# A change to a kernel

A Trainium2 kernel in raw Bass. Each change is traced through the code before it is run; then its result is given, and at the end why.

## The inputs

The reference program's inputs, by name, type and shape:

~~~text
x: float32 [16, 512, 128]
adj: int32 [16, 512, 512]
L0_gnn_W: float32 [128, 128]
L0_gnn_a_1: float32 [128, 1]
L0_gnn_a_2: float32 [128, 1]
L0_gnn_a_12: float32 [128, 128]
L0_gnn_W_1: float32 [128, 128]
L0_gnn_W_2: float32 [128, 128]
L0_ffn_gate_w: float32 [128, 16]
L0_ffn_gate_b: float32 [16]
L0_ffn_w1: float32 [16, 128, 256]
L0_ffn_b1: float32 [16, 256]
L0_ffn_w2: float32 [16, 256, 128]
L0_ffn_b2: float32 [16, 128]
L0_ffn_gamma: float32 [128]
L0_ffn_beta: float32 [128]
~~~

## The kernel

This version passes the check below. Parts that the changes do not touch are left out, as marked.

~~~python
from contextlib import ExitStack
import concourse.bass as bass
from concourse import mybir
F32 = mybir.dt.float32
BF16 = mybir.dt.bfloat16
I32 = mybir.dt.int32
U32 = mybir.dt.uint32
ALU = mybir.AluOpType
ACT = mybir.ActivationFunctionType
AX_X = mybir.AxisListType.X
P = 128
ALPHA = 0.2
NEG_INF = -9e15
EPS = 1e-5
FAR = 1 << 20
def graph_attention_and_routed_experts(nc, x, adj, W, a_1, a_2, a_12, W_1, W_2, gate_w, gate_b, w1, b1, w2, b2,
                                       gamma, beta, out):
    G, N, D = x.shape
    TPG = N // P
    TILES = G * TPG
    TOK = G * N
    E, _, F = w1.shape
    FC = F // P
    K = 2
    assert D == P and N == 512 and FC == 2 and E == 16
    META = 2
    ROW = D + META
    BIN = TOK + P
    PAD_ROW = E * BIN
    TU = 16
    XS = 16
    WS = 12
    NB = 8
    XT = TOK * K // P + E
    XC = 2
    XB = 8
    XP = XT // XC
    assert XT % TU == 0
    TURNS = XT // TU
    assert 2 * (TURNS - 1) == G
    YB = 4
    OB = 4
    VB = 4
    RB = 4
    bins = nc.dram_tensor("expert_bins", (PAD_ROW + P, ROW), F32, kind="Internal").ap()
    results = nc.dram_tensor("expert_results", (TOK * K, D), F32, kind="Internal").ap()
    with ExitStack() as ctx:
        def sb(name, shape, dt=F32):
            return ctx.enter_context(nc.sbuf_tensor(name, shape, dt))
        def sem(name):
            return ctx.enter_context(nc.semaphore(name))
        bank = [ctx.enter_context(nc.psum_tensor(f"bank{i}", [P, 512], F32)) for i in range(8)]
# ... lines 53 to 59 left out
        ones = sb("ones", [P, P])
# ... lines 61 to 66 left out
        WT = sb("WT", [P, D])
# ... lines 68 to 78 left out
        b1_cols = sb("b1_cols", [P, E * FC])
        b2_all = sb("b2_all", [P, E * D])
        gamma_all = sb("gamma_all", [P, D])
        beta_all = sb("beta_all", [P, D])
        x_sb = sb("x_sb", [P, TILES, D])
        token2 = sb("token2", [P, K, TILES], U32)
        row_min = sb("row_min", [P, TPG])
        row_sum = sb("row_sum", [P, TILES])
        gap = sb("gap", [P, TPG])
        gate_exp = sb("gate_exp", [P, TPG])
        gate_sum = sb("gate_sum", [P, TPG])
        with ExitStack() as graph_only:
            adj_sb = graph_only.enter_context(nc.sbuf_tensor("adj_sb", [P, TPG, N], I32))
            no_edge = graph_only.enter_context(nc.sbuf_tensor("no_edge", [P, TPG, N], BF16))
            relu4 = graph_only.enter_context(nc.sbuf_tensor("relu4", [P, 2, N], F32))
            prob = graph_only.enter_context(nc.sbuf_tensor("prob", [P, TPG, N], F32))
        yy = sb("yy", [P, YB, TPG, K * D])
        outn = sb("outn", [P, OB, TPG, D])
        feat = sb("feat", [P, TPG, D])
        featT = sb("featT", [P, 2, N])
        qT = sb("qT", [P, 2, N])
        vh = sb("vh", [P, 2, TPG, 2 * D])
        probT = sb("probT", [P, 2, N])
        z = sb("z", [P, TPG, D])
        z_exp = sb("z_exp", [P, TPG, D])
        rinv = sb("rinv", [P, TPG])
# ... lines 105 to 109 left out
        row_out = sb("row_out", [P, RB, K, TPG, ROW])
# ... lines 111 to 124 left out
        PADC = 8
# ... lines 126 to 152 left out
        s_pow = [sem("feat_rstd_step"), sem("row_rstd_step")]
        s_feat, s_x2n = sem("feat_made"), sem("rows_made")
        s_ft, s_ft_sb = sem("featT_done"), sem("featT_copied")
        s_qt, s_qt_sb = sem("qT_done"), sem("qT_copied")
        s_logit, s_fshift = sem("logits_done"), sem("feat_shift_made")
        s_hv, s_hv_sb = sem("vh_done"), sem("vh_copied")
        s_s, s_relu, s_em, s_exp = sem("scores_done"), sem("relu_made"), sem("masked_logits_made"), sem("prob_made")
        s_pt, s_pte, s_pto = sem("probT_done"), sem("probT_even_copied"), sem("probT_odd_copied")
        s_pv, s_z, s_e = sem("pv_done"), sem("z_made"), sem("elu_exp_made")
        s_zs = sem("z_steps")
        s_x2t, s_x2t_sb = sem("x2T_done"), sem("x2T_copied")
        s_gate = sem("gate_steps")
        s_member, s_rank, s_slot = sem("member_made"), sem("rank_done"), sem("slots_made")
        s_bin = [sem(f"rows_in_bins_{r}") for r in range(RB)]
        s_tab, s_tab_done, s_pad = sem("table_steps"), sem("table_made"), sem("padding_written")
        s_diag, s_spread = sem("table_diagonals_made"), sem("table_spread")
        s_padrow = sem("pad_tile_written")
        s_xg = [sem(f"tokens_loaded_{u}") for u in range(XS)]
        s_tx, s_xgt = sem("xgT_done"), sem("xgT_copied")
        s_mm1, s_hr = sem("hidden_done"), sem("hidden_relu_made")
        s_w1 = [sem(f"expert_w1_loaded_{u}") for u in range(WS)]
        s_mm2, s_y = sem("expert_out_done"), sem("expert_out_made")
        s_sc = [sem(f"results_scattered_{u}") for u in range(XS)]
        s_gap, s_gexp, s_biased = sem("gap_made"), sem("gate_exp_made"), sem("bias_added")
        s_yy = [sem(f"results_loaded_{u}") for u in range(YB)]
        s_fvar = sem("final_var_made")
        s_sum, s_fs, s_beta = sem("tokens_summed"), sem("final_stats"), sem("beta_added")
        s_shift = sem("final_shift_made")
        s_fg, s_fmv, s_frs, s_fn, s_fo = sem("gamma_used"), sem("final_var"), sem("final_rstd"), sem("final_normed"), sem("final_made")
        s_out = sem("out_stored")
        s_settled = {name: sem(f"waited_{name}") for name in ("Pool", "DVE")}
        def wait_for(eng, s, value):
            if not isinstance(value, int) or value > 0:
                eng.wait_ge(s, value)
        def settle(eng):
            eng.sem_inc(s_settled[eng.engine.name], 1)
        def tiles_of(array, k):
            return array[:, k * TPG:(k + 1) * TPG] if isinstance(k, int) else array[:, bass.ds(k * TPG, TPG)]
        def xg_of(k):
            return x_sb[:, k * TPG:(k + 1) * TPG, :] if isinstance(k, int) else x_sb[:, bass.ds(k * TPG, TPG), :]
        res_v = results.rearrange("(g i p k) d -> g p i (k d)", g=G, p=P, k=K)
        def load_results(eng, g):
            eng.dma_start(yy[:, g % YB, :, :], res_v[g]).then_inc(s_yy[g % YB], 16)
        def tile_at(array, k, i):
            t = k * TPG + i
            return array[:, bass.ds(t, 1)] if not isinstance(t, int) else array[:, t:t + 1]
        class Steps:
            def __init__(self, eng, s, turn, each, done=0):
                self.eng, self.s, self.turn, self.each, self.n = eng, s, turn, each, done
            def did(self, ins):
                ins.then_inc(self.s, 1)
                self.n += 1
            def wait(self):
                self.eng.wait_ge(self.s, self.turn * self.each + self.n)
            def end(self):
                assert self.n == self.each, (self.n, self.each)
        def turns(body, after=3):
            for k in range(-2, G + after):
                body(k, k % 2, k // 2)
        def has(k, back):
            return not isinstance(k, int) or 0 <= k - back < G
        named = [0]
        def int_registers(eng, table, at, n, high):
            named[0] += 1
            regs = [eng.alloc_register(f"{table.name}_{named[0]}_{i}") for i in range(n)]
            eng.reg_load(regs, table[0:1, bass.ds(at, n)] if not isinstance(at, int) else table[0:1, at:at + n])
            out = [nc.s_assert_within(eng.snap(r), 0, high, skip_runtime_bounds_check_because="made from counts")
                   for r in regs]
            return out, regs
        class TileNumbers:
            def __init__(self, eng, table, high):
                self.eng, self.table, self.high = eng, table, high
                self.held = {}
            def fetch(self, k):
                if k >= TURNS or k in self.held:
                    return
                old = self.held.pop(k - 2, None)
                if old is not None:
                    for r in old[1]:
                        self.eng.free_register(r)
                self.held[k] = int_registers(self.eng, self.table, k * TU, TU, self.high)
            def of(self, t):
                self.fetch(t // TU)
                return self.held[t // TU][0][t % TU]
            def ahead(self, t):
                if t % TU == TU // 2:
                    self.fetch(t // TU + 1)
        LAG = 3
        def xT_of(t):
            return bank[t % NB][:, 0:P]
        def hidden_of(t, c):
            return bank[t % NB][:, (1 + c) * P:(2 + c) * P]
        def out_psum(t):
            return bank[t % NB][:, 3 * P:3 * P + D]
        def free_registers(eng, regs):
            for r in regs:
                eng.free_register(r)
        LATE = 5
        GATE_STEPS, SLOT_STEPS = 3, 3
        def bin_wait(eng, g):
            if g >= 0:
                eng.wait_ge(s_bin[g % RB], 16 * K * TPG * (g // RB + 1))
        block = ctx.enter_context(nc.Block())
        @block.sync
        def _(sp):
            x_v = x.rearrange("g (i p) d -> g p i d", p=P)
            adj_v = adj.rearrange("g (i p) j -> g p i j", p=P)
            def bcast(v, n):
                return v.rearrange("(a n) -> a n", a=1).to_broadcast((P, n))
            def load_x(g):
                sp.dma_start(xg_of(g), x_v[g]).then_inc(s_x[g % 3], 16)
            def load_adj(g):
                wait_for(sp, s_mask, g)
                sp.dma_start(adj_sb[:, :, :], adj_v[g]).then_inc(s_adj, 16)
# ... lines 267 to 292 left out
            for e in range(E // 2):
                sp.dma_start(bins[bass.ds(at[e], P), :], pad_rows[:, :]).then_inc(s_pad, 16)
            free_registers(sp, regs)
            sp.wait_ge(s_tab_done, 1)
            starts = TileNumbers(sp, first_row_i, PAD_ROW)
            experts = TileNumbers(sp, expert_i, E - 1)
            def load_w1(t):
                e = experts.of(t)
                wait_for(sp, s_mm1, t - WS + 1)
                sp.dma_start(w1_cur[:, t % WS, :], w1[bass.ds(e, 1)].rearrange("a p f -> p (a f)")).then_inc(s_w1[t % WS], 16)
            for t in range(WS):
                load_w1(t)
            starts.fetch(0)
            sp.wait_ge(s_pad, 16 * E)
            for g in range(G - RB, G):
                bin_wait(sp, g)
            for t in range(XT):
                row = starts.of(t)
                wait_for(sp, s_sc[t % XS], 16 * (t // XS))
                sp.dma_start(xg[:, t % XS, :], bins[bass.ds(row, P), :]).then_inc(s_xg[t % XS], 16)
                if t >= WS:
                    load_w1(t)
                starts.ahead(t)
                experts.ahead(t)
            for u in range(XS):
                sp.wait_ge(s_sc[u], 16 * (XT // XS))
            out_v = out.rearrange("g (i p) d -> g p i d", p=P)
            for g in range(YB):
# ... lines 321 to 333 left out
        def _(pool):
# ... lines 335 to 357 left out
            def rstds(o, n, made, done):
                pool.wait_ge(made, n)
                settle(pool)
                nc.gpsimd.tensor_scalar(var_eps[:, o:o + TPG], mv[:, o:o + TPG, 1:2].rearrange("p a b -> p (a b)"), EPS,
                                        None, ALU.add).then_inc(s_pow[o // TPG], 1)
                pool.wait_ge(s_pow[o // TPG], n)
                if o == 0:
                    wait_for(pool, s_feat, n - 1)
                nc.gpsimd.tensor_tensor(rstd[:, o:o + TPG], var_eps[:, o:o + TPG], half[:, o:o + TPG],
                                        ALU.pow).then_inc(done, 1)
            def scatter_row(g, i, j):
                r = g % RB
                nc.gpsimd.indirect_dma_start(bins, bass.IndirectOffsetOnAxis(ap=slots[:, r, i, j:j + 1], axis=0),
                                             row_out[:, r, j, i, :], None).then_inc(s_bin[r], 16)
            def after_masked(k, i):
                if has(k, 0):
                    pool.wait_ge(s_em, k * TPG + i + 1)
            def after_prob(k, n):
                if has(k, 0):
                    pool.wait_ge(s_exp, k * TPG + n)
            def body(k, b, h):
                if has(k, 4):
                    pool.wait_ge(s_slot, k - 3)
                    pool.wait_ge(s_row_out, k - 3)
                    settle(pool)
                    scatter_row(k - 4, 0, 0)
                    after_masked(k, 0)
                    scatter_row(k - 4, 0, 1)
                    after_prob(k, 1)
                    scatter_row(k - 4, 1, 0)
                    after_masked(k, 1)
                    scatter_row(k - 4, 1, 1)
                if has(k, -2):
                    rstds(0, k + 3, s_mv1, s_rs1)
                if has(k, 4):
                    scatter_row(k - 4, 2, 0)
                if has(k, 2):
                    rstds(TPG, k - 1, s_mv2, s_rs2)
                if has(k, 4):
                    after_masked(k, 2)
                    scatter_row(k - 4, 2, 1)
                    after_masked(k, 3)
                    scatter_row(k - 4, 3, 0)
                    after_prob(k, 3)
                    scatter_row(k - 4, 3, 1)
            turns(body, 4)
            def scatter_results(t):
                pool.wait_ge(s_y, t + 1)
                nc.gpsimd.indirect_dma_start(results, bass.IndirectOffsetOnAxis(ap=xg[:, t % XS, D:D + 1].bitcast(U32), axis=0),
                                             y[:, t % XS, :], None, bounds_check=TOK * K - 1,
                                             oob_is_err=False).then_inc(s_sc[t % XS], 16)
            for t in range(XT):
                scatter_results(t)
            def final_power(g):
                pool.wait_ge(s_fvar, g + 1)
                nc.gpsimd.tensor_tensor(final_rstd[:, g % VB, :], final_var[:, g % VB, :], half[:, 0:TPG], ALU.pow).then_inc(s_frs, 1)
            def gamma_product(g):
                pool.wait_ge(s_fn, g + 1)
                nc.gpsimd.tensor_tensor(outn[:, g % OB, :, :], outn[:, g % OB, :, :],
                                        gamma_all[:, :].rearrange("p (a d) -> p a d", a=1).to_broadcast((P, TPG, D)),
                                        ALU.mult).then_inc(s_fg, 1)
# ... lines 419 to 427 left out
        def _(act):
# ... lines 429 to 433 left out
            def copied(ins):
                ins.then_inc(s_wt_sb, 1)
# ... lines 436 to 441 left out
            copied(nc.scalar.copy(u2[:, :], bank[1][:, D + 1:D + 2]))
            def pt_copy(g, i):
                n = g * TPG + i
                act.wait_ge(s_pt, n + 1)
                wait_for(act, s_pv, n - 1)
                nc.scalar.copy(probT[:, i % 2, :], bank[2 + i % 2][:, :]).then_inc(s_pto if i % 2 else s_pte, 1)
            def relu(k, i):
                act.wait_ge(s_s, k * TPG + i + 1)
                nc.scalar.activation(relu4[:, i % 2, :], bank[i % 2][:, :], ACT.Relu, scale=4.0).then_inc(s_relu, 1)
            def exps(k, i):
                act.wait_ge(s_em, k * TPG + i + 1)
                nc.scalar.activation(prob[:, i, :], prob[:, i, :], ACT.Exp, bias=row_min[:, i:i + 1], scale=-1.0,
                                     accum_out=tile_at(row_sum, k, i)).then_inc(s_exp, 1)
            def elu_exp(g):
                act.wait_ge(s_z, g + 1)
                nc.scalar.activation(z_exp[:, :, :], z[:, :, :], ACT.Exp).then_inc(s_e, 1)
            def rows_copy(g):
                act.wait_ge(s_x2t, g + 1)
                nc.scalar.copy(x2T[:, :], bank[7][:, :]).then_inc(s_x2t_sb, 1)
            def products_copy(k, b):
                for pair in range(2):
                    act.wait_ge(s_hv, 2 * k + pair + 1)
                    if pair == 0:
                        wait_for(act, s_z, k - 1)
                    nc.scalar.copy(vh[:, b, 2 * pair:2 * pair + 2, :].rearrange("p a b -> p (a b)"),
                                   bank[4 + pair][:, :]).then_inc(s_hv_sb, 1)
            def features_copy(g, b):
                act.wait_ge(s_ft, g + 1)
                nc.scalar.activation(featT[:, b, :], bank[4][:, :], ACT.Identity, bias=ones[:, 0:1]).then_inc(s_ft_sb, 1)
            def queries_copy(g, b):
                act.wait_ge(s_qt, g + 1)
                if g == 0:
                    act.wait_ge(s_u1, 2)
                nc.scalar.activation(qT[:, b, :], bank[5][:, :], ACT.Identity, bias=u1[:, :]).then_inc(s_qt_sb, 1)
            def rows_out(g):
                act.wait_ge(s_x2n, g + 1)
                nc.scalar.copy(row_out[:, g % RB, 1, :, 0:D], row_out[:, g % RB, 0, :, 0:D]).then_inc(s_row_out, 1)
            def features(g):
                act.wait_ge(s_fshift, g + 1)
                wait_for(act, s_ft, g)
                for c in range(TPG):
                    last = nc.scalar.activation(feat[:, c, :], x_sb[:, g * TPG + c, :], ACT.Identity,
                                                bias=feat_shift[:, c:c + 1], scale=rstd[:, c:c + 1])
                last.then_inc(s_feat, 1)
            def gate_exps(g):
                act.wait_ge(s_gap, g + 1)
                wait_for(act, s_slot, g)
                nc.scalar.activation(gate_exp[:, :], gap[:, :], ACT.Exp).then_inc(s_gexp, 1)
            def body(k, b, h):
                if has(k, 0):
                    relu(k, 0)
                if has(k, 1):
                    pt_copy(k - 1, 0)
                if has(k, 0):
                    relu(k, 1)
                    exps(k, 0)
                if has(k, 3):
                    rows_copy(k - 3)
                if has(k, 1):
                    pt_copy(k - 1, 1)
                if has(k, 0):
                    products_copy(k, b)
                if has(k, 1):
                    pt_copy(k - 1, 2)
                if has(k, 2):
                    elu_exp(k - 2)
                if has(k, 0):
                    exps(k, 1)
                    relu(k, 2)
                if k == 0:
                    features(1)
                if has(k, -1):
                    features_copy(k + 1, 1 - b)
                if has(k, 3):
                    rows_out(k - 3)
                    gate_exps(k - 3)
                if has(k, 0):
                    relu(k, 3)
                    exps(k, 3)
                if has(k, -1):
                    queries_copy(k + 1, 1 - b)
                if has(k, 0):
                    exps(k, 2)
                if has(k, -2) and k != -1:
                    features(k + 2)
            turns(body)
            act.wait_ge(s_tab, 1)
            at, regs = int_registers(act, base_i, E // 2, E // 2, PAD_ROW)
            for e in range(E // 2):
                act.dma_start(bins[bass.ds(at[e], P), :], pad_rows[:, :]).then_inc(s_pad, 16)
            free_registers(act, regs)
            act.wait_ge(s_tab_done, 1)
# ... lines 534 to 536 left out
            def x_copy(t):
                act.wait_ge(s_tx, t + 1)
                wait_for(act, s_mm1, t - NB + 1)
                nc.scalar.copy(xgT[:, t % NB, :], xT_of(t)).then_inc(s_xgt, 1)
            def hidden_relu(t):
                e = experts.of(t)
                act.wait_ge(s_mm1, t + 1)
                wait_for(act, s_mm2, t - NB + 1)
                for c in range(FC):
                    r = nc.scalar.activation(hidT[:, t % NB, c * P:(c + 1) * P], hidden_of(t, c), ACT.Relu,
                                             bias=b1_cols[:, bass.ds(e * FC + c, 1)])
                r.then_inc(s_hr, 1)
# ... lines 549 to 554 left out
            def normalise(g):
                act.wait_ge(s_shift, g + 1)
                wait_for(act, s_fo, g - OB + 1)
                for i in range(TPG):
                    r = nc.scalar.activation(outn[:, g % OB, i, :], bank[4 + g % 4][:, i * P:(i + 1) * P], ACT.Identity,
                                             bias=shift[:, g % VB, i:i + 1], scale=final_rstd[:, g % VB, i:i + 1])
                r.then_inc(s_fn, 1)
# ... lines 562 to 564 left out
        def _(pe):
# ... lines 566 to 578 left out
            pe.wait_ge(s_wt_sb, 5)
            mm(bank[1][:, 2 * D:2 * D + 1], ones[:, :], u1[:, :], start=True, stop=True).then_inc(s_wt, 1)
            pe.wait_ge(s_M, 3)
            mm(bank[0][:, 0:1], M_sb[:, :], ones[:, 0:1], start=True, stop=True).then_inc(s_wt, 1)
            def prob_transposes(g, i):
                pe.wait_ge(s_exp, g * TPG + i + 1)
                wait_for(pe, s_pto if i % 2 else s_pte, g * 2 + i // 2)
                for c in range(TPG):
                    last = nc.tensor.transpose(bank[2 + i % 2][:, c * P:(c + 1) * P], prob[:, i, c * P:(c + 1) * P],
                                               ident[:, :])
                last.then_inc(s_pt, 1)
            def scores(k, b, i):
                if i == 0:
                    pe.wait_ge(s_mask, k + 1)
                    pe.wait_ge(s_qt_sb, k + 1)
                wait_for(pe, s_em, k * TPG + i - 1)
                mm(bank[i % 2][:, :], ident_bf[:, :], no_edge[:, i, :], start=True, stop=False)
                mm(bank[i % 2][:, :], qT[:, b, i * P:(i + 1) * P], featT[:, b, :], start=False, stop=True).then_inc(s_s, 1)
            def values(g, b, i):
                if i == 0:
                    wait_for(pe, s_z, g)
                    pe.wait_ge(s_hv_sb, 2 * g + 2)
                pe.wait_ge(s_pto if i % 2 else s_pte, g * 2 + i // 2 + 1)
                for c in range(TPG):
                    last = mm(bank[6][:, i * P:(i + 1) * P], probT[:, i % 2, c * P:(c + 1) * P], vh[:, b, c, 0:D],
                              start=(c == 0), stop=(c == TPG - 1))
                last.then_inc(s_pv, 1)
            def ranks(g):
                pe.wait_ge(s_member, g + 1)
                for a in range(TPG + 1):
                    o = bank[7][:, E * (a + 1):E * (a + 2)]
                    for c in range(a):
                        last = mm(o, ones_bf[:, :], member[:, c, :], start=(c == 0), stop=(a == TPG and c == a - 1))
                    if a < TPG:
                        last = mm(o, before_bf[:, :], member[:, a, :], start=(a == 0), stop=True)
                last.then_inc(s_rank, 1)
            def features_products(k, b):
                pe.wait_ge(s_ft_sb, k + 1)
                pe.wait_ge(s_qt_sb, k + 1)
                if k == 0:
                    pe.wait_ge(s_W21, 1)
                for i in range(TPG):
                    last = mm(bank[4 + i // 2][:, (i % 2) * 2 * D:(i % 2 + 1) * 2 * D],
                              featT[:, b, i * P:(i + 1) * P], W21[:, :], start=True, stop=True)
                    if i % 2:
                        last.then_inc(s_hv, 1)
            def rows_transposes(g):
                pe.wait_ge(s_x2n, g + 1)
                wait_for(pe, s_slot, g)
                for c in range(TPG):
                    last = nc.tensor.transpose(bank[7][:, c * P:(c + 1) * P], row_out[:, g % RB, 0, c, 0:D], ident[:, :])
                last.then_inc(s_x2t, 1)
            def logits(g):
                pe.wait_ge(s_x2t_sb, g + 1)
                if g == 0:
                    pe.wait_ge(s_gate_w, 16 * 2)
                for c in range(TPG):
                    last = mm(bank[7][:, E * (c + 1):E * (c + 2)], x2T[:, c * P:(c + 1) * P], gate_sb[:, :],
                              start=True, stop=True)
                last.then_inc(s_logit, 1)
            def features_transposes(g):
                pe.wait_ge(s_feat, g + 1)
                wait_for(pe, s_hv_sb, 2 * g - 1)
                for i in range(TPG):
                    last = nc.tensor.transpose(bank[4][:, i * P:(i + 1) * P], feat[:, i, :], ident[:, :])
                last.then_inc(s_ft, 1)
            def queries(g, b):
                pe.wait_ge(s_ft_sb, g + 1)
                wait_for(pe, s_hv_sb, 2 * g)
                mm(bank[5][:, :], M_sb[:, :], featT[:, b, :], start=True, stop=True).then_inc(s_qt, 1)
            def body(k, b, h):
                if has(k, 1):
                    prob_transposes(k - 1, 0)
                if has(k, 0):
                    scores(k, b, 0)
                if has(k, 1):
                    prob_transposes(k - 1, 1)
                if has(k, 0):
                    scores(k, b, 1)
                if has(k, 3):
                    rows_transposes(k - 3)
                if has(k, 0):
                    features_products(k, b)
                if has(k, 3):
                    logits(k - 3)
                if has(k, 1):
                    prob_transposes(k - 1, 2)
                    prob_transposes(k - 1, 3)
                    values(k - 1, 1 - b, 0)
                if has(k, 0):
                    scores(k, b, 2)
                if has(k, -1):
                    features_transposes(k + 1)
                if has(k, 3):
                    ranks(k - 3)
                if has(k, 0):
                    scores(k, b, 3)
                if has(k, 1):
                    values(k - 1, 1 - b, 1)
                if has(k, -1):
                    queries(k + 1, 1 - b)
                if has(k, 1):
                    values(k - 1, 1 - b, 2)
                    values(k - 1, 1 - b, 3)
# ... lines 683 to 692 left out
            def x_transpose(t):
                pe.wait_ge(s_xg[t % XS], 16 * (t // XS + 1))
                wait_for(pe, s_biased, t - NB + 1)
                nc.tensor.transpose(xT_of(t), xg[:, t % XS, 0:D], ident[:, :]).then_inc(s_tx, 1)
            def first(t):
                pe.wait_ge(s_xgt, t + 1)
                pe.wait_ge(s_w1[t % WS], 16 * (t // WS + 1))
                for c in range(FC):
                    m1 = mm(hidden_of(t, c), w1_cur[:, t % WS, c * P:(c + 1) * P], xgT[:, t % NB, :], start=True, stop=True)
                m1.then_inc(s_mm1, 1)
            def second(t):
                e = experts.of(t)
                pe.wait_ge(s_hr, t + 1)
                for c in range(FC):
                    m2 = mm(out_psum(t), hidT[:, t % NB, c * P:(c + 1) * P],
                            w2_sb[:, bass.ds((e * FC + c) * D, D)], start=(c == 0), stop=(c == FC - 1))
                m2.then_inc(s_mm2, 1)
            for step in range(XT + 2 * LAG):
# ... lines 711 to 715 left out
                if step < XT:
                    x_transpose(step)
            pe.wait_ge(s_biased, XT)
            for g in range(G):
                pe.wait_ge(s_yy[g % YB], 16 * (g // YB + 1))
# ... lines 721 to 726 left out
        def _(dve):
            V = nc.vector
            def xt(k, i):
                t = k * TPG + i
                return x_sb[:, t, :] if isinstance(t, int) else x_sb[:, bass.ds(t, 1), :].rearrange("p a d -> p (a d)")
            def mask(k):
                dve.wait_ge(s_adj, 16 * (k + 1))
                wait_for(dve, s_s, k * TPG)
                V.tensor_scalar(no_edge[:, :, :], adj_sb[:, :, :], 0.0, NEG_INF, ALU.is_le, ALU.mult).then_inc(s_mask, 1)
            def stats(k, o, s_stats, s_made):
                settle(dve)
                for i in range(TPG):
                    last = V.bn_stats(bn[:, o + i, :], xt(k, i))
                last.then_inc(s_stats, 1)
                dve.wait_ge(s_stats, k + 1)
                settle(dve)
                for i in range(TPG):
                    last = V.bn_aggr(mv[:, o + i, :], bn[:, o + i, :])
                last.then_inc(s_made, 1)
            V.memset(mv[:, :, :], 1.0).then_inc(s_bn, 1)
            dve.wait_ge(s_bn, 1)
            def scores(k, i):
                dve.wait_ge(s_relu, k * TPG + i + 1)
                wait_for(dve, s_pt, (k - 1) * TPG + i + 1)
                settle(dve)
                V.tensor_tensor_reduce(prob[:, i, :], bank[i % 2][:, :], relu4[:, i % 2, :], -ALPHA, 3e38,
                                       ALU.add, ALU.min, row_min[:, i:i + 1]).then_inc(s_em, 1)
            def pt_copy(g, i):
                n = g * TPG + i
                dve.wait_ge(s_pt, n + 1)
                wait_for(dve, s_pv, n - 1)
                V.tensor_copy(probT[:, i % 2, :], bank[2 + i % 2][:, :]).then_inc(s_pto, 1)
            def elu_parts(g, b):
                zs = Steps(dve, s_zs, g, 3)
                dve.wait_ge(s_pv, (g + 1) * TPG)
                zs.did(V.reciprocal(rinv[:, :], tiles_of(row_sum, g)))
                zs.wait()
                for i in range(TPG):
                    last = V.scalar_tensor_tensor(out=z[:, i, :], in0=bank[6][:, i * P:(i + 1) * P],
                                                  scalar=rinv[:, i:i + 1], in1=vh[:, b, i, D:2 * D], op0=ALU.mult,
                                                  op1=ALU.add)
                last.then_inc(s_z, 1)
            def elu_sum(g):
                zs = Steps(dve, s_zs, g, 3, 1)
                dve.wait_ge(s_z, g + 1)
                zs.did(V.scalar_tensor_tensor(out=xg_of(g), in0=z[:, :, :], scalar=0.0, in1=xg_of(g),
                                              op0=ALU.max, op1=ALU.add))
                dve.wait_ge(s_e, g + 1)
                zs.wait()
                zs.did(V.scalar_tensor_tensor(out=xg_of(g), in0=z_exp[:, :, :], scalar=1.0, in1=xg_of(g),
                                              op0=ALU.min, op1=ALU.add))
                zs.wait()
                zs.end()
            def feature_shift(g):
                dve.wait_ge(s_rs1, g + 1)
                wait_for(dve, s_feat, g)
                V.scalar_tensor_tensor(out=feat_shift[:, :], in0=mv[:, 0:TPG, 0:1].rearrange("p a b -> p (a b)"), scalar=-1.0,
                                       in1=rstd[:, 0:TPG], op0=ALU.mult, op1=ALU.mult).then_inc(s_fshift, 1)
            def rows(g):
                dve.wait_ge(s_rs2, g + 1)
                bin_wait(dve, g - RB)
                for i in range(TPG):
                    last = V.tensor_scalar(row_out[:, g % RB, 0, i, 0:D], xt(g, i), mv[:, TPG + i, 0:1],
                                           rstd[:, TPG + i:TPG + i + 1], ALU.subtract, ALU.mult)
                last.then_inc(s_x2n, 1)
            def query_weights():
                dve.wait_ge(s_wt_sb, 5)
                dve.wait_ge(s_wt, 3)
                V.tensor_reduce(M_rows[:, 0:1], bank[2][:, 0:D], AX_X, ALU.add).then_inc(s_M, 1)
                dve.wait_ge(s_M, 1)
                V.tensor_scalar(M_rows[:, 1:2], M_rows[:, 0:1], u2[:, 0:1], -1.0 / D, ALU.subtract, ALU.mult).then_inc(s_M, 1)
                dve.wait_ge(s_M, 2)
                V.tensor_scalar(M_sb[:, :], bank[2][:, 0:D], M_rows[:, 1:2], None, ALU.add).then_inc(s_M, 1)
            def query_bias():
                dve.wait_ge(s_wt, 4)
                V.scalar_tensor_tensor(out=u1[:, :], in0=bank[1][:, 2 * D:2 * D + 1], scalar=-1.0 / D, in1=u1[:, :],
                                       op0=ALU.mult, op1=ALU.add).then_inc(s_u1, 1)
                V.scalar_tensor_tensor(out=W21[:, :], in0=bank[3][:, 0:2 * D], scalar=-1.0 / D, in1=W21[:, :],
                                       op0=ALU.mult, op1=ALU.add).then_inc(s_W21, 1)
                dve.wait_ge(s_wt, 5)
                dve.wait_ge(s_u1, 1)
                V.tensor_tensor(u1[:, :], u1[:, :], bank[0][:, 0:1], ALU.subtract).then_inc(s_u1, 1)
            def first_stats(g):
                dve.wait_ge(s_x[g % 3], 16 * (g // 3 + 1))
                stats(g, 0, s_bn1, s_mv1)
            def body(k, b, h):
                if k == -2:
                    first_stats(0)
                    query_weights()
                    feature_shift(0)
                    query_bias()
                    return
                if k == -1:
                    mask(0)
                    first_stats(1)
                    return
                if has(k, 0):
                    scores(k, 0)
                if has(k, 2):
                    elu_parts(k - 2, b)
                if has(k, 0):
                    scores(k, 1)
                if k == 0:
                    feature_shift(1)
                if has(k, -2):
                    first_stats(k + 2)
                if has(k, 3):
                    gate(k - 3)
                if has(k, 2):
                    elu_sum(k - 2)
                    stats(k - 2, TPG, s_bn2, s_mv2)
                if has(k, 0):
                    scores(k, 2)
                    scores(k, 3)
                if has(k, 1):
                    pt_copy(k - 1, 3)
                if has(k, 3):
                    slot(k - 3)
                if has(k, -2):
                    feature_shift(k + 2)
                if has(k, -1):
                    mask(k + 1)
                if has(k, 2):
                    rows(k - 2)
            def gate(g):
# ... lines 852 to 855 left out
                s.did(V.tensor_tensor(logit[:, :, :], bank[7][:, E:E + TPG * E].rearrange("p (a e) -> p a e", a=TPG),
                                      gate_bias[:, :].rearrange("p (a e) -> p a e", a=1).to_broadcast((P, TPG, E)), ALU.add))
                s.wait()
                settle(dve)
                for i in range(TPG):
                    last = V.max(top[:, i, :], logit[:, i, :])
                s.did(last)
                s.wait()
                settle(dve)
                for i in range(TPG):
                    V.max_index(top_no[:, i, :], top[:, i, :], logit[:, i, :])
                wait_for(dve, s_gexp, g)
                V.tensor_tensor(gap[:, :], top[:, :, 1:2].rearrange("p a b -> p (a b)"),
                                top[:, :, 0:1].rearrange("p a b -> p (a b)"), ALU.subtract).then_inc(s_gap, 1)
                dve.wait_ge(s_gap, g + 1)
                s.did(V.tensor_tensor(onehot[:, :, :].rearrange("p (a k) e -> p a k e", k=K),
                                      expert_no[:, :].rearrange("p (a k e) -> p a k e", a=1, k=1).to_broadcast((P, TPG, K, E)),
                                      top_no[:, :, 0:K].rearrange("p a (k e) -> p a k e", e=1).to_broadcast((P, TPG, K, E)),
                                      ALU.is_equal))
                s.wait()
                oh = onehot[:, :, :].rearrange("p (a k) e -> p a k e", k=K)
                V.tensor_tensor(member[:, :, :], oh[:, :, 0, :], oh[:, :, 1, :], ALU.add).then_inc(s_member, 1)
                s.end()
            def slot(g):
                s, r = Steps(dve, s_slots, g, SLOT_STEPS), g % RB
                dve.wait_ge(s_rank, g + 1)
                s.did(V.tensor_tensor(place[:, :, :], bank[7][:, E:(TPG + 1) * E].rearrange("p (a e) -> p a e", a=TPG),
                                      base[:, :].rearrange("p (a e) -> p a e", a=1).to_broadcast((P, TPG, E)), ALU.add))
                dve.wait_ge(s_gexp, g + 1)
                V.tensor_scalar(gate_sum[:, :], gate_exp[:, :], 1.0 / K, 1.0 / K, ALU.mult, ALU.add)
                V.tensor_copy(row_out[:, r, :, :, D:D + 1].rearrange("p j a b -> p j (a b)").bitcast(U32),
                              token2[:, :, g * TPG:(g + 1) * TPG])
                s.wait()
                V.tensor_tensor(picked[:, :, :].rearrange("p (a k) e -> p a k e", k=K),
                                onehot[:, :, :].rearrange("p (a k) e -> p a k e", k=K),
                                place[:, :, :].rearrange("p a (k e) -> p a k e", k=1).to_broadcast((P, TPG, K, E)), ALU.mult)
                s.did(V.tensor_tensor(base[:, :], base[:, :], bank[7][:, (TPG + 1) * E:(TPG + 2) * E], ALU.add))
                s.wait()
                s.did(V.reciprocal(row_out[:, r, 0, :, D + 1:D + 2].rearrange("p a b -> p (a b)"), gate_sum[:, :]))
                s.wait()
                V.tensor_tensor(row_out[:, r, 1, :, D + 1:D + 2].rearrange("p a b -> p (a b)"), gate_exp[:, :],
                                row_out[:, r, 0, :, D + 1:D + 2].rearrange("p a b -> p (a b)"), ALU.mult)
                with nc.allow_low_precision(reason="summed in float32; row numbers are whole"):
                    V.tensor_reduce(slots[:, r, :, :].rearrange("p a k -> p (a k)"), picked[:, :, :], AX_X,
                                    ALU.add).then_inc(s_slot, 1)
                s.end()
            dve.wait_ge(s_const, 1)
            turns(body)
            tb = Steps(dve, s_tab, 0, 999)
            dve.wait_ge(s_b1, 1)
            V.tensor_copy(b1_cols[:, :], bank[1][:, 0:E * FC]).then_inc(s_b1_cols, 1)
            dve.wait_ge(s_slots, G * SLOT_STEPS)
            tb.did(V.tensor_copy(base_i[:, :], base[:, :]))
            tb.did(V.tensor_tensor(cnt[:, :], base[:, :], bin_start[:, :], ALU.subtract))
            tb.wait()
            tb.did(V.tensor_scalar(cnt_i[:, :], cnt[:, :], float(P - 1), None, ALU.add))
            tb.did(V.memset(scan[0][:, :], 0.0))
            tb.did(V.memset(scan[1][:, :], 0.0))
            tb.wait()
            tb.did(V.tensor_scalar(ntile_i[:, :], cnt_i[:, :], 7, None, ALU.logical_shift_right))
            tb.wait()
            tb.did(V.tensor_copy(scan[0][:, PADC:], ntile_i[:, :]))
            for n, by in enumerate((1, 2, 4, 8)):
                tb.wait()
                a, b = scan[n % 2], scan[1 - n % 2]
                tb.did(V.tensor_tensor(b[:, PADC:], a[:, PADC:], a[:, PADC - by:PADC + E - by], ALU.add))
            tb.wait()
            ends = scan[0][:, PADC:].rearrange("p (a e) -> p a e", a=1).to_broadcast((P, XC, E))
            tb.did(V.tensor_tensor(passed[:, :, :], ends,
                                   tile_no[:, :].rearrange("p (a e) -> p a e", e=1).to_broadcast((P, XC, E)), ALU.is_le))
            tb.wait()
            tb.did(V.tensor_reduce(col[:, 0, :], passed[:, :, :], AX_X, ALU.add))
            tb.did(V.tensor_tensor(passed_ends[:, :, :], passed[:, :, :], ends, ALU.mult))
            tb.wait()
            tb.did(V.tensor_reduce(col[:, 1, :], passed_ends[:, :, :], AX_X, ALU.max))
            tb.did(V.tensor_scalar(col[:, 3, :], col[:, 0, :], float(E - 1), None, ALU.min))
            tb.wait()
            tb.did(V.tensor_tensor(col[:, 1, :], tile_no[:, :], col[:, 1, :], ALU.subtract))
            tb.did(V.tensor_scalar(col[:, 2, :], col[:, 0, :], float(BIN), None, ALU.mult))
            tb.wait()
            tb.did(V.scalar_tensor_tensor(out=col[:, 2, :], in0=col[:, 1, :], scalar=float(P), in1=col[:, 2, :],
                                          op0=ALU.mult, op1=ALU.add))
            tb.wait()
            for j in range(2):
                for c in range(XC):
# ... lines 941 to 949 left out
            def out_of(t):
                e, v = experts.of(t), t % XS
                dve.wait_ge(s_mm2, t + 1)
                wait_for(dve, s_sc[v], 16 * (t // XS))
                V.tensor_tensor(y[:, v, :], out_psum(t), b2_all[:, bass.ds(e * D, D)], ALU.add).then_inc(s_biased, 1)
                dve.wait_ge(s_biased, t + 1)
                V.scalar_tensor_tensor(out=y[:, v, :], in0=y[:, v, :], scalar=xg[:, v, D + 1:D + 2], in1=xg[:, v, 0:D],
                                       op0=ALU.mult, op1=ALU.add).then_inc(s_y, 1)
            def add_beta(g):
                V.scalar_tensor_tensor(out=xg_of(g), in0=xg_of(g), scalar=-1.0,
                                       in1=beta_all[:, :].rearrange("p (a d) -> p a d", a=1).to_broadcast((P, TPG, D)),
                                       op0=ALU.add, op1=ALU.add).then_inc(s_beta, 1)
            for t in range(XT):
                out_of(t)
# ... lines 964 to 966 left out
            def final_stats(g):
                dve.wait_ge(s_sum, g + 1)
                for i in range(TPG):
                    r = V.bn_stats(bn[:, i, :], bank[4 + g % 4][:, i * P:(i + 1) * P])
                r.then_inc(s_fs, 1)
            def final_shift(g):
                dve.wait_ge(s_frs, g + 1)
                V.scalar_tensor_tensor(out=shift[:, g % VB, :], in0=final_mv[:, g % VB, :, 0:1].rearrange("p a b -> p (a b)"),
                                       scalar=-1.0, in1=final_rstd[:, g % VB, :], op0=ALU.mult,
                                       op1=ALU.mult).then_inc(s_shift, 1)
            def final_variance(g):
                dve.wait_ge(s_fs, g + 1)
                for i in range(TPG):
                    r = V.bn_aggr(final_mv[:, g % VB, i, :], bn[:, i, :])
                r.then_inc(s_fmv, 1)
                dve.wait_ge(s_fmv, g + 1)
                V.tensor_scalar(final_var[:, g % VB, :], final_mv[:, g % VB, :, 1:2].rearrange("p a b -> p (a b)"), K * K * EPS,
                                None, ALU.add).then_inc(s_fvar, 1)
            def final_sum(g):
                dve.wait_ge(s_fg, g + 1)
                V.tensor_tensor(xg_of(g), outn[:, g % OB, :, :], xg_of(g), ALU.add).then_inc(s_fo, 1)
# ... lines 988 to 997 left out
_INS = ["x", "adj", "L0_gnn_W", "L0_gnn_a_1", "L0_gnn_a_2", "L0_gnn_a_12", "L0_gnn_W_1", "L0_gnn_W_2", "L0_ffn_gate_w",
        "L0_ffn_gate_b", "L0_ffn_w1", "L0_ffn_b1", "L0_ffn_w2", "L0_ffn_b2", "L0_ffn_gamma", "L0_ffn_beta"]
def kernel(**inputs):
# ... lines 1001 to 1006 left out
    for name in _INS:
        a = _np.ascontiguousarray(inputs[name])
        arrays[f"in_{name}_dram"] = a
        args.append(nc.dram_tensor(f"in_{name}_dram", a.shape, _mybir.dt.from_np(a.dtype), kind="ExternalInput").ap())
    out = nc.dram_tensor("out_0_dram", arrays["in_x_dram"].shape, _mybir.dt.float32, kind="ExternalOutput").ap()
# ... lines 1012 to 1015 left out
~~~

## The check

Each version is built for the chip and then run in the instruction-level simulator with its race detector on. The run must end, and the outputs must be finite and agree with the reference within bounds. A version can fail by a data race, a semaphore race, a deadlock, NaN or inf, wrong values, a read of memory that it has not written, or a refusal by the build. The simulator fills memory that was never written with NaN and refuses most reads of bytes that still belong to an earlier tile.

## Change 1, to the kernel above

~~~diff
--- before.py
+++ after.py
@@ -303,11 +303,14 @@
             for t in range(WS):
                 load_w1(t)
             starts.fetch(0)
-            sp.wait_ge(s_pad, 16 * E)
-            for g in range(G - RB, G):
+            for g in range(RB):
                 bin_wait(sp, g)
             for t in range(XT):
                 row = starts.of(t)
+                if t == 4:
+                    sp.wait_ge(s_pad, 16 * E)
+                    for g in range(G - RB, G):
+                        bin_wait(sp, g)
                 wait_for(sp, s_sc[t % XS], 16 * (t // XS))
                 sp.dma_start(xg[:, t % XS, :], bins[bass.ds(row, P), :]).then_inc(s_xg[t % XS], 16)
                 if t >= WS:
~~~

### Trace

1. The diff has one hunk, on the SP queue.
- `sp.wait_ge(s_pad, 16 * E)` and the waits for graphs `G - RB` to `G - 1` leave the place before the gather loop.
- `for g in range(RB): bin_wait(sp, g)` takes that place.
- At `t == 4` the removed waits reappear, after `starts.of(t)` and before the fifth gather.
- Touched: the DRAM tensor `bins`, `s_bin[0..3]` and `s_pad`. No shape, slot or engine operand changes.

2. Which waits do gathers 0 to 3 still have? `bin_wait` asks `s_bin[g] >= 16 * 2 * 4 * 1 = 128` for g = 0..3, which is eight scatters of one graph. Those gathers also follow `sp.wait_ge(s_tab_done, 1)`. They no longer follow the 16 pad writes or the scatters of the last four graphs.

3. How far does `s_tab_done` reach? DVE runs `rows(g)` with `bin_wait(dve, g - RB)`. For g = G-1 that waits for graph G-5, and earlier calls cover earlier graphs. DVE starts the table after `turns(body)`, so SP inherits completion of graphs 0..G-5. Only G-4..G-1 and the padding are unordered with gathers 0..3.

4. Can the new 128 be met by the wrong increments? Graph g+4 cannot scatter before DVE's `rows(g+4)` has seen 128 on `s_bin[g]`, since the scatter waits for `s_row_out` and ACT's copy waits for `s_x2n`. All eight first-round scatters therefore complete before any second-round increment. This fits the Trainium skill's DMA page, where only the full count means landed data.

5. Which rows do gathers 0..3 read? `starts` gives 128 rows per tile, and the table makes row = expert * BIN + 128 * (tile - earlier ends). Tile 0 starts in the first non-empty expert. If expert 0 has at least 512 rows, these gathers read exactly bin rows 0..511.

6. What is G? XT = 8G + 16, and XC = 2 splits `tile_no` into XP = XT/2 rows. One column would suffice for XT up to 128, so XC = 2 suggests XT > 128 and G of at least 16. XP <= 128 bounds G by 30. G = 16 gives XT = 144, TURNS = 9 and `2 * (9 - 1) == 16`. The inputs fix it too: x is float32 [16, 512, 128] and `G, N, D = x.shape`.

7. With G = 16, 16384 assignments over 16 experts average 1024 rows each, or 64 per graph. `base` advances after each graph, so rows sit in graph order. Graphs 0..11 fill about rows 0..767 of expert 0; graphs 12..15 fill about 768..1023; padding begins near 1024. Gathers 0..3 stop at row 511. Expert 0 needs at least 512 rows from the first twelve graphs, about 43 per graph, for disjointness.

8. Would skew break that? A strongly unpopular expert 0 would put late rows, padding or expert 1 rows into tiles 0..3, a race on `bins`. Features are normalised, and the +1 in `featT` is cancelled in `W21` by the `-1.0 / D` correction, so no large common direction appears. The input values are not printed; this stays open.

9. Could the check treat any scatter as touching all of `bins`? In the version before the change, ACT waits only for `s_tab` and writes `bins[bass.ds(at[e], P), :]`, while Pool's last scatters may be in flight with no printed order. SP's and ACT's pad writes are unordered with each other too. That version passes, so overlap must be judged on actual rows, or such scatters do not count.

10. At `t == 4` the waits ask 16 * 16 = 256 on `s_pad` and the final `s_bin` counts. All eight SP pad writes precede the loop, and ACT's do not depend on gathers. Pool's gather consumers come after `turns(body, 4)`, so scatters issue first. No cycle forms. Tile 4 onwards has every original wait.

11. Do later steps rely on early padding? `x_transpose` waits `s_xg`, and `scatter_results` reads its index from the gathered row. With tiles 0..3 full of real rows, no pad content is needed. Slots `xg[:, 0..3, :]` are fresh at this point.

12. Weighing: the riskiest access is the gather of tile 3, rows 384..511, unordered with the last four graphs. `bin_wait(dve, g - RB)` closes it when those rows come from graphs up to G-5. The main danger is B through skewed routing. A pass is somewhat more likely.

Verdict before the run: it passes the check (chance of passing: 56 in 100).

### Result

The version failed with a data race.

~~~text
RaceCondition: Single-core race (core 0)
READ(expert_bins) without proper synchronization with prior op WRITE(expert_bins) that updates rows_in_bins_0 to 416, but this READ only waited on rows_in_bins_0 >= 384. Both are SDMA packets (numbered per (queue, engine) ring, over the whole run, in the order their producers registered them): prior is packet #97 on SWDGE queue 0 (qPoolDynamic) engine 11; current is packets on HWDGE queue of SP (qSPDynamicHW) engines 0,1,2,3,4,5,6,7,8,9,10,11,12,13,14,15 (#62 on engine 0): different DMA queues, and nothing but a waited semaphore orders packets across queues. Remedy: wait the earlier DMA's sema [cut]
Prior Instruction I-3140 :  PL DMACopy out=[dt.float32@expert_bins_set:[[130, 133248], [1, 130]]] in=[dt.float32@row_out_set+520:[[4160, 128], [1, 130]], dt.uint32@slots_set+1:[[32, 128], [1, 1]], R[Pool_last_index_3138]] queue=qPoolDynamic mode=Copy oob_is_err=True cce_op=AluOpType.bypass single_packet=False ant_dge_precooked=False  update:S[rows_in_bins_0]+=16
Current Instruction I-304 :  SP DMACopy out=[dt.float32@xg_set:[[2080, 128], [1, 130]], R64[SP_bcreg0_lo:SP_bcreg0_hi]] in=[dt.float32@expert_bins_set:R[SP_tmp_302][[130, 128], [1, 130]], R64[SP_bcreg0_lo:SP_bcreg0_hi]] queue=qSPDynamicHW mode=Copy oob_is_err=True cce_op=AluOpType.bypass single_packet=False ant_dge_precooked=True  update:S[tokens_loaded_0]+=16
~~~

## Why change 1 failed

Another version passed the same check. Against the failing version (the hunks that bear on the fault; 11 others are left out):

~~~diff
--- before.py
+++ after.py
@@ -303,14 +302,11 @@
             for t in range(WS):
                 load_w1(t)
             starts.fetch(0)
-            for g in range(RB):
+            sp.wait_ge(s_pad, 16 * E)
+            for g in range(G - RB, G):
                 bin_wait(sp, g)
             for t in range(XT):
                 row = starts.of(t)
-                if t == 4:
-                    sp.wait_ge(s_pad, 16 * E)
-                    for g in range(G - RB, G):
-                        bin_wait(sp, g)
                 wait_for(sp, s_sc[t % XS], 16 * (t // XS))
                 sp.dma_start(xg[:, t % XS, :], bins[bass.ds(row, P), :]).then_inc(s_xg[t % XS], 16)
                 if t >= WS:
~~~

The message pairs the scatter `scatter_row(12, 0, 1)` with the gather of tile 0. `expert_bins` has 133248 rows. Less 128, over 16, that gives `BIN` 8320, so TOK 8192 and G 16. Each graph adds 8 × 16 = 128 to its semaphore. 384 is three graphs (0, 4, 8); 416 is graph 12's second scatter, which `slots_set+1` and `row_out_set+520` confirm. A gather on `tokens_loaded_0` without the later waits can only be t = 0.

SP's 384 was not asked by the new `for g in range(RB):` loop, which asks only 128. It is likely inherited through `s_tab_done` from DVE's `bin_wait(dve, g - RB)`, in `rows(12)`. The change moved `sp.wait_ge(s_pad, 16 * E)` and the `range(G - RB, G)` waits behind four gathers whose row is a register.

The repair's printed hunk puts both back before the gather loop; its `bin_wait(sp, 12)` asks 512 on `s_bin[0]`. That is a cure. The rule is in the message and in the Trainium skill's DMA page: only a waited completion semaphore orders DMAs across queues. A chip could therefore gather stale rows wherever the rows meet. Whether the detector compared actual rows or took the scatter as the whole tensor is not printed, so harm with this input is not settled.

The trace in hindsight. Steps 2 and 3 had the cause: "Only G-4..G-1 and the padding are unordered with gathers 0..3". Step 7 went wrong by replacing that missing order with an average, "or 64 per graph". Nothing printed bounds from below the rows an expert gets from the first twelve graphs; `starts` and `slots` come from runtime counts.

Step 8 defended the average with the wrong lines. The gate does not multiply `featT` by `W21`: it uses `x2T`, `gate_sb` and `gate_bias`, whose values can skew routing however centred the features are. Step 11 then took "tiles 0..3 full of real rows" as fact.

Step 12 named tile 3 as riskiest; the failing read is tile 0. Step 4 was right but missed that the added wait for 128 is idle beside the inherited 384. Step 6's inferred G = 16 is confirmed. Step 9 is plausible: ACT's pad writes wait only for `s_tab` in the passing kernel. Its alternative that "such scatters do not count" fails for this read, since the message names a scatter as the prior write. It does not show that rows were disjoint here.

To carry over. When a wait for the last scatters is moved behind gathers whose row comes from runtime counts, work out what order the gathers still inherit. Do not let an expected data distribution stand in for the missing semaphore wait.
